# A change to a kernel

A Trainium2 kernel in raw Bass. Each change is traced through the code before it is run; then its result is given, and at the end why.

## The inputs

From the reference program:

~~~python
kernel_name = 'mk_hybrid_d1_jaxref_r8_64d692'
~~~

The reference program's inputs, by name, type and shape:

~~~text
L0_attn_a_x: float32 [16, 256, 128]
L0_attn_a_wq: float32 [128, 128]
L0_attn_a_bq: float32 [128]
L0_attn_a_wk: float32 [128, 128]
L0_attn_a_bk: float32 [128]
L0_attn_a_wv: float32 [128, 128]
L0_attn_a_bv: float32 [128]
L0_attn_a_wo: float32 [128, 128]
L0_attn_a_bo: float32 [128]
L0_attn_b_W_qkv: float32 [128, 384]
L0_attn_b_b_qkv: float32 [384]
L0_attn_b_W_proj: float32 [128, 128]
L0_attn_b_b_proj: float32 [128]
L0_ffn_Wr: float32 [128, 8]
L0_ffn_Wg: float32 [8, 128, 512]
L0_ffn_Wu: float32 [8, 128, 512]
L0_ffn_Wd: float32 [8, 512, 128]
~~~

## The kernel

This version passes the check below. Parts that the changes do not touch are left out, as marked.

~~~python
import math
import struct
from contextlib import ExitStack
import concourse.bass as bass
from concourse import mybir
F32 = mybir.dt.float32
BF16 = mybir.dt.bfloat16
I32 = mybir.dt.int32
ALU = mybir.AluOpType
ACT = mybir.ActivationFunctionType
AX_X = mybir.AxisListType.X
P = 128
B, T, D = 16, 256, 128
H, HD = 16, 8
NBLK = B * T // P
TERMS = 6
ROWS = TERMS * HD
E, HID = 8, 512
HB = HID // P
G = 2
HALF = NBLK // 2
SIZE = (16, 16)
BASE = (0, SIZE[0])
QUADS = (SIZE[0] // 4, SIZE[1] // 4)
TILES = 2 * NBLK + E - 1
OWN = 2 * SIZE[0] + E - 1
EARLY = 2 * SIZE[0] - E + 1
PART = SIZE[1] // 2
OWN_A = 2 * (SIZE[0] + PART) + E - 1
CST_DESC, CST_TILE, CST_HEAD, CST_TRIU = 0, E, E + TILES, E + TILES + P
CST_COLS = CST_TRIU + P
FETCH = 3
EPS = 1e-5
NEG = -3.0e38
MINUS_ONES = struct.unpack("<f", bytes([0x80, 0xBF, 0x80, 0xBF]))[0]
DEPTH_SCALE = float(12.0 ** -0.5)
PCH = 23
MASKED = B - 2
POS = [8 * (h // 8) + 4 * (h % 2) + (h % 8) // 2 for h in range(H)]
RING = 3
RSQRT_MAGIC = float(0x5F3759DF)
def blocks(n):
    return NBLK * (n // G) + BASE[n % G]
def quads(n):
    return blocks(n) // 4
def after(eng, sem, value):
    if isinstance(value, int) and value <= 0:
        return
    eng.wait_ge(sem, value)
class Layer:
    pass
def build(nc, A, out):
    with ExitStack() as ctx:
        def sb(name, shape, dt=F32):
            return ctx.enter_context(nc.sbuf_tensor(name, shape, dt))
        def psum(name):
            return ctx.enter_context(nc.psum_tensor(name, [P, 512], F32))
        def sem(name):
            return ctx.enter_context(nc.semaphore(name))
        def dram(name, shape, dt=F32):
            return nc.dram_tensor(name, shape, dt, kind="Internal").ap()
        psS = [psum("psS0"), psum("psS1")]
        psT = [psum("psT0"), psum("psT1")]
        psO = [psum("psO0"), psum("psO1")]
        psM = psum("psM")
        psN = psum("psN")
        psY = [psN, psO[0]]
        x = sb("x", [P, NBLK, D])
        cst = sb("cst", [P, CST_COLS])
        mean_rstd = sb("mean_rstd", [P, NBLK, 2])
        bn6 = sb("bn6", [P, NBLK, 6])
        nwt = sb("nwt", [P, 3, NBLK])
        ident = sb("ident", [P, P])
        identb = sb("identb", [P, P], BF16)
        trib = sb("trib", [P, P], BF16)
        tritb = sb("tritb", [P, P], BF16)
        ones_row = sb("ones_row", [1, T])
        xs = sb("xs", [P, 2, D])
        xT = [sb(f"xT{r}", [P, T]) for r in range(RING)]
        qk = sb("qk", [P, 2, T])
        rest = sb("rest", [P, 2, T])
        part = sb("part", [P, 2, 3, T], BF16)
        qst = [sb(f"qst{r}", [P, 8, T], BF16) for r in range(RING)]
        kst = [sb(f"kst{r}", [P, 8, T], BF16) for r in range(RING)]
        vp = [sb(f"vp{r}", [P, 2, H * 32 + 16]) for r in range(RING)]
        mx3 = sb("mx3", [P, 2, 3, 8])
        mxu = sb("mxu", [P, 2, 2, 8])
        mrow = sb("mrow", [8, 2, T], BF16)
        pT = sb("pT", [P, 8, 512])
        oT = sb("oT", [P, 2, T])
        rden = sb("rden", [P, H])
        on = sb("on", [P, D])
        onT = sb("onT", [P, D])
# ... lines 94 to 98 left out
        prow = sb("prow", [1, 8, H])
        half = sb("half", [1, 2, H])
        scb = [sb(f"scb{r}", [P, 2, H]) for r in range(RING)]
        neg_shift = [sb(f"neg_shift{r}", [8, 2]) for r in range(RING)]
# ... lines 103 to 106 left out
        def gathered(g, pair):
            return pT_rows[:, pair, :] if g == 0 else xn[:, pair, :]
        triu = sb("triu", [P, P], BF16)
        onesb = sb("onesb", [P, P], BF16)
# ... lines 111 to 154 left out
        s_lnA = sem("s_lnA")
        s_const = sem("s_const")
        s_const_dve = sem("s_const_dve")
        s_chain = sem("s_chain")
        s_ln = [sem("s_ln0"), sem("s_ln1"), sem("s_ln2"), sem("s_ln3")]
# ... lines 160 to 177 left out
        def link(ins):
            chain[0] += 1
            ins.then_inc(s_chain, 1)
            nc.vector.wait_ge(s_chain, chain[0])
        SEMS = ["w", "w_vo", "wp", "bcol_ps", "bcol", "xs", "xT_ps", "xT", "qk_ps", "qk", "split", "scr_w", "stack",
# ... lines 183 to 187 left out
        def layer(tag, causal):
            L = Layer()
            L.tag, L.causal = tag, causal
            L.s = {n: sem(f"{tag}_{n}") for n in SEMS}
            L.w_in = sb(f"w_in{tag}", [P, 4, D])
            L.w_perm = sb(f"w_perm{tag}", [P, 2, D])
            L.b_in, L.b_perm = b_in, b_perm
            L.b_wide = sb(f"b_wide{tag}", [P, 2, D])
            L.b_col = sb(f"b_col{tag}", [P, 2])
            L.pe_hook = L.act_hook = L.dve_hook = L.pool_hook = L.sp_hook = None
            return L
        LA = layer("A", True)
        LB = layer("B", False)
        LB.s["pT"] = LB.s["exp"]
        def heads_of(v):
            return v[:, :, 0:32 * H].rearrange("p k (h c) -> p k h c", c=32)
        def kcols(L):
            return 384 if L.causal else 512
        def pe_setup(pe, L):
            s = L.s
            pe.wait_ge(s["wp"], 4)
            pe.wait_ge(s_const_dve, 2)
            for o in range(2):
                last = nc.tensor.matmul(psM[:, o:o + 1], L.b_perm[0:1, o, :], ones_row[0:1, 0:1],
                                        start=(o == 0), stop=True, skip_group_check=True)
            last.then_inc(s["bcol_ps"], 1)
        def pe_xT(pe, L, j):
            s = L.s
            after(pe, s["xs"], j + 1)
            if not L.causal:
                after(pe, s["bc"], 2 * (j - 1))
                after(pe, s["row"], 4 * j)
            after(pe, s["v"], j - 2)
            after(pe, s["qk"], 2 * j)
            after(pe, s["bcol"], 1)
            after(pe, s["v_ps"], j - 4)
            for k in range(2):
                last = nc.tensor.transpose(psM[:, k * P:(k + 1) * P], xs[:, k, :], ident[:])
            last.then_inc(s["xT_ps"], 1)
        def pe_qk(pe, L, j):
            s = L.s
            after(pe, s["xT"], j + 1)
            for o in range(2):
                last = nc.tensor.matmul(psM[:, o * T:(o + 1) * T], L.w_perm[:, o, :], xT[j % 3][:],
                                        start=(o == 0), stop=True, skip_group_check=True)
            last.then_inc(s["qk_ps"], 1)
        def pe_qsum(pe, L, j):
            s = L.s
            after(pe, s["col"], 4 * j + 2)
            after(pe, s["v"], j - 1)
            after(pe, s["bc"], 2 * (j - 1))
            nc.tensor.matmul(psM[:, 0:T], head_ones, absq[:],
                             start=True, stop=True, skip_group_check=True).then_inc(s["qsum_ps"], 1)
        def pe_rows(pe, L, j):
            s = L.s
            after(pe, s["col"], 4 * j + 4)
            after(pe, s["qsum"], j + 1)
            for i in range(4):
                last = nc.tensor.transpose(psM[0:1, i * P:(i + 1) * P], st[:, i:i + 1], ident[:])
            last.then_inc(s["row_ps"], 1)
        def pe_step(pe, L, j, c, P_, V_, S_, T_, O_):
# ... lines 249 to 252 left out
            def pv_quad(b, r, q):
# ... lines 254 to 260 left out
                for kb in range(2):
                    for i in range(4):
# ... lines 263 to 267 left out
                        else:
                            dst, src = (0, T), (T, 2 * T)
                        o0, v0 = region * T, 32 * h + 16 * (1 - pair)
                        last = nc.tensor.matmul(psO[0][32 * i:32 * i + 32, o0 + dst[0]:o0 + dst[1]],
                                                vp[r][:, kb, v0:v0 + 32], pT[:, h % 8, src[0]:src[1]],
                                                start=(q == 0 and kb == 0), stop=(pair == 1 and kb == 1),
                                                skip_group_check=True)
                last.then_inc(s["PV"], 1)
            def out_transposes(qb):
                for q in range(2):
                    last = nc.tensor.transpose(psN[:, q * P:(q + 1) * P], oT[:, q, qb * P:(qb + 1) * P], ident[:])
                last.then_inc(s["tO_ps"], 1)
            def out_transpose_on(qb):
                after(pe, s["on"], 2 * bO + qb + 1)
                nc.tensor.transpose(psN[:, 0:P], on[:], ident[:]).then_inc(s["onT_ps"], 1)
            def out_project(qb):
                after(pe, s["onT"], 2 * bO + qb + 1)
                nc.tensor.matmul(psN[:, P:2 * P], onT[:], L.w_in[:, 3, :], start=True, stop=True).then_inc(s["y"], 1)
            def max_transposes(b, u):
                for qb in range(2):
                    src = mxu if L.causal else mx3
                    last = nc.tensor.transpose((psM, psN)[u][0:8, qb * P:(qb + 1) * P], src[:, u, qb, :], ident[:])
                last.then_inc(s["mT"], 1)
            for h in range(H):
                par, t = h % 2, h // 2
                r64 = slice(64 * par, 64 * par + ROWS)
                m64 = slice(64 * (1 - par), 64 * (1 - par) + ROWS + 2)
                def scores(half):
                    ps, q_, k_ = psS[par], qst[rS], kst[rS]
                    q0 = slice(half * P, half * P + P)
                    n = P if L.causal and half == 0 else T
                    c0 = (P if L.causal else T) * half
                    return nc.tensor.matmul(ps[:, c0:c0 + n], q_[r64, t, q0], k_[r64, t, 0:n],
                                            start=(half == 0), stop=True, skip_group_check=True)
                def scores_t(half):
                    ps, q_, k_ = psT[1 - par], qst[rT], kst[rT]
                    q0 = P if L.causal and half == 1 else 0
                    c0 = T * half
                    return nc.tensor.matmul(ps[:, c0:c0 + T - q0], k_[m64, t, half * P:half * P + P], q_[m64, t, q0:T],
                                            start=(half == 0 or not L.causal), stop=True, skip_group_check=True)
                if S_:
                    if h == 0:
                        after(pe, s["stack"], 64 * (bS + 1))
                    after(pe, s["mx"], 16 * bS + h - 1)
                    last_s = scores(0)
                if T_:
                    if h % 8 == 0:
                        after(pe, s["mrow"], 32 * (2 * bT + h // 8 + 1))
                    after(pe, s["exp"], 16 * bT + h - 1)
                    last_t = scores_t(0)
                if S_:
                    last_s = scores(1)
                if T_:
                    last_t = scores_t(1)
                    if L.causal and bT >= MASKED:
                        diag = psT[1 - par][:, 0:3 * P].rearrange("p (a k) -> p a k", a=3)[:, 0:3:2, :]
                        last_t = nc.tensor.matmul(diag, identb[:], tritb[:].unsqueeze(1).to_broadcast([P, 2, P]),
                                                  start=False, stop=True, skip_group_check=True)
                    last_t.then_inc(s["ST"], 1)
                if S_ and L.causal:
                    last_s = nc.tensor.matmul(psS[par][:, 0:3 * P].rearrange("p (a k) -> p a k", a=3)[:, 0:3:2, :],
                                              identb[:], trib[:].unsqueeze(1).to_broadcast([P, 2, P]),
                                              start=False, stop=True, skip_group_check=True)
                if S_:
                    last_s.then_inc(s["S"], 1)
                if T_ and h in (5, 9, 13):
                    pv_quad(bT, rT, (h - 5) // 4)
                if h == 1:
                    if T_:
                        after(pe, s["mxu"] if L.causal else s["mx"], (2 if L.causal else 16) * (bT + 1))
                        after(pe, s["x1"], 2 * bO)
                        max_transposes(bT, 1)
                    if O_:
                        pv_quad(bO, rO, 3)
                if h == 1 and S_ and not L.causal:
                    after(pe, s["pool"], PCH * (j - 1))
                    after(pe, s["v"], bS)
                    after(pe, s["row"], 4 * j if P_ else 4 * min(j, B))
                    nc.tensor.matmul(psM[:, 0:2 * H], ones_row[0:1, 0:P],
                                     prow[0:1, 0:2, :].rearrange("p a h -> p (a h)"),
                                     start=True, stop=True, skip_group_check=True)
                    for u in range(2):
                        last = nc.tensor.matmul(psM[0:8, 2 * H + u:2 * H + u + 1],
                                                prow[0:1, 2, 8 * u:8 * u + 8], ones_row[0:1, 0:1],
                                                start=False, stop=True, skip_group_check=True)
                    last.then_inc(s["bc_ps"], 1)
                if h == (2 if L.causal else 3) and P_:
# ... lines 355 to 357 left out
                if h == 12 and V_:
# ... lines 359 to 366 left out
                    for k in range(2):
                        last = nc.tensor.matmul(psM[:, k * P:(k + 1) * P], xT[rS][:, k * P:(k + 1) * P],
                                                L.w_in[:, 2, :], start=(k == 0), stop=True, skip_group_check=True)
                    last.then_inc(s["v_ps"], 1)
                if h == 14 and P_ and not L.causal:
# ... lines 372 to 401 left out
        def act_setup(act, L):
            act.wait_ge(L.s["bcol_ps"], 1)
            nc.scalar.activation(L.b_col[:], psM[:, 0:2], ACT.Copy).then_inc(L.s["bcol"], 1)
            act.wait_ge(L.s["bcol"], 1)
        def act_xT(act, L, j):
            after(act, L.s["xT_ps"], j + 1)
            after(act, L.s["v_ps"], j - 2)
            nc.scalar.activation(xT[j % 3][:], psM[:, 0:T], ACT.Copy).then_inc(L.s["xT"], 1)
        def act_qk(act, L, j, o):
            s = L.s
            after(act, s["qk_ps"], j + 1)
            after(act, s["split"], 4 * j)
            if not L.causal:
                after(act, s["col"], 4 * j)
            nc.scalar.activation(qk[:, o, :], psM[:, o * T:(o + 1) * T], ACT.Identity,
                                 bias=L.b_col[:, o:o + 1]).then_inc(s["qk"], 1)
        def act_abs(act, L, j):
            after(act, L.s["qk"], 2 * j + 2)
            after(act, L.s["qsum_ps"], j)
            nc.scalar.activation(absq[:], qk[:, 0, :], ACT.Abs).then_inc(L.s["col"], 1)
        def act_sum(act, L, j, i):
            s = L.s
            after(act, s["row_ps"], j)
            after(act, s["col"], 4 * j)
            src = (qk[:, 0, :], qk[:, 1, :], xT[j % 3][:])[i - 1]
            if i == 3:
                after(act, s["xT"], j + 1)
            nc.scalar.activation(junk[:, i - 1, :], src, ACT.Square if i == 1 else ACT.Abs,
                                 accum_out=st[:, i:i + 1]).then_inc(s["col"], 1)
        def act_step(act, L, j, c, P_, V_, S_, T_, O_):
# ... lines 432 to 435 left out
            def split_copy(i):
                after(act, s["qk"], 2 * (j + 1))
                after(act, s["scr_w"], 96 * j)
                after(act, s["split"], 4 * j + 2 * i)
                src = qk if i == 0 else rest
                nc.scalar.activation(part[:, :, i, :], src[:], ACT.Copy).then_inc(s["split"], 1)
            def high_max(b, u, ring):
                after(act, s["mT"], 2 * b + u + 1)
                after(act, s["mscr"], 16 * (2 * b + u))
                if L.causal:
                    nc.scalar.activation(mrow[0:8, 0, :], (psM, psN)[u][0:8, 0:T], ACT.Copy).then_inc(s["m1"], 1)
                else:
                    after(act, s["bc"], 2 * (b + 1))
                    nc.scalar.activation(mrow[0:8, 0, :], (psM, psN)[u][0:8, 0:T], ACT.Identity,
                                         bias=neg_shift[ring][0:8, u:u + 1]).then_inc(s["m1"], 1)
            def evac_oT(b):
                after(act, s["PV"], 4 * b + 4)
                after(act, s["tO_ps"], 2 * b)
                nc.scalar.activation(oT[:], psO[0][:].rearrange("p (a t) -> p a t", a=2),
                                     ACT.Copy).then_inc(s["oT"], 1)
            def evac_onT(qb):
                after(act, s["onT_ps"], 2 * bO + qb + 1)
                after(act, s["y"], 2 * bO + qb)
                nc.scalar.activation(onT[:], psN[:, 0:P], ACT.Copy).then_inc(s["onT"], 1)
            for h in range(H):
# ... lines 461 to 476 left out
                if T_:
# ... lines 478 to 480 left out
                    if L.causal:
                        nc.scalar.activation(pT[:, g % 8, 0:cols], psT[g % 2][:, 0:cols], ACT.Exp,
                                             scale=float(HD) ** -0.5).then_inc(s["exp"], 1)
                    else:
                        i = POS[g]
                        r = (c - 3) % 3
                        nc.scalar.activation(pT[:, g % 8, 0:cols], psT[g % 2][:, 0:cols], ACT.Exp,
                                             scale=scb[r][:, 0, i:i + 1],
                                             bias=scb[r][:, 1, i:i + 1]).then_inc(s["exp"], 1)
# ... lines 490 to 495 left out
        def dve_setup(dve, L):
            s = L.s
            dve.wait_ge(s["w"], 16 * 4)
            for o in range(2):
                nc.vector.tensor_copy(L.w_perm[:, o, :].rearrange("p (a t i) -> p a t i", a=2, t=8),
                                      L.w_in[:, o, :].rearrange("p (t a i) -> p a t i", a=2, t=8)).then_inc(s["wp"], 1)
                nc.vector.tensor_copy(L.b_perm[:, o, :].rearrange("p (a t i) -> p a t i", a=2, t=8),
                                      L.b_in[:, o, :].rearrange("p (t a i) -> p a t i", a=2, t=8)).then_inc(s["wp"], 1)
        def dve_xs(dve, L, j):
            after(dve, L.s["xT_ps"], j)
            for k in range(2):
                blk = 2 * j + k
                ins = nc.vector.tensor_scalar(xs[:, k, :].unsqueeze(1), x[:, bass.ds(blk, 1), :],
                                              mean_rstd[:, bass.ds(blk, 1), 0:1].rearrange("p a b -> p (a b)"),
                                              mean_rstd[:, bass.ds(blk, 1), 1:2].rearrange("p a b -> p (a b)"),
                                              ALU.subtract, ALU.mult)
            ins.then_inc(L.s["xs"], 1)
        def dve_seed(dve, L, b):
            s = L.s
            after(dve, s["pool"], PCH * b + 2)
            nc.vector.tensor_scalar(prow[0:1, 6, :].bitcast(I32), prow[0:1, 4, :].bitcast(I32), 1, None,
                                    ALU.logical_shift_right).then_inc(s["seed"], 1)
            after(dve, s["seed"], 2 * b + 1)
            nc.vector.tensor_scalar(prow[0:1, 7, :].bitcast(I32), prow[0:1, 6, :].bitcast(I32), -1.0,
                                    RSQRT_MAGIC, ALU.mult, ALU.add).then_inc(s["seed"], 1)
        def dve_qmax(dve, L, j):
            after(dve, L.s["qsum_ps"], j + 1)
            after(dve, L.s["row_ps"], j)
            nc.vector.tensor_reduce(st[:, 0:1], psM[:, 0:T], AX_X, ALU.max).then_inc(L.s["qsum"], 1)
# ... lines 525 to 537 left out
        def dve_step(dve, L, j, c, P_, V_, S_, T_, O_):
# ... lines 539 to 541 left out
            C_ = not L.causal and 0 <= j - 1 < B
            def split_rest(i):
                after(dve, s["qk"], 2 * (j + 1))
                after(dve, s["split"], 4 * j + 2 * i + 1)
                o = part[:, :, 2, :] if i else rest[:]
                nc.vector.tensor_tensor(out=o, in0=rest[:] if i else qk[:], in1=part[:, :, i, :],
                                        op=ALU.subtract).then_inc(s["split"], 1)
            def low_max(b, u, ring):
                after(dve, s["m1"], 2 * b + u + 1)
                shift = 0.0 if L.causal else neg_shift[ring][0:8, u:u + 1]
                nc.vector.scalar_tensor_tensor(out=mrow[0:8, 1, :], in0=(psM, psN)[u][0:8, 0:T], scalar=shift,
                                               in1=mrow[0:8, 0, :], op0=ALU.add,
                                               op1=ALU.subtract).then_inc(s["m2"], 1)
            def normalise(qb):
                after(dve, s["tO_ps"], 2 * bO + qb + 1)
                after(dve, s["onT_ps"], 2 * bO + qb)
                o4 = psN[:, 0:2 * P].rearrange("p (m a c) -> p m a c", a=2, c=2 * HD)
                den = rden[:].rearrange("p (m a) -> p m a", a=2)
                nc.vector.reciprocal(den, o4[:, :, :, HD]).then_inc(s["rden"], 1)
                after(dve, s["rden"], 2 * bO + qb + 1)
                nc.vector.tensor_tensor(out=on[:].rearrange("p (a m c) -> p m a c", a=2, c=HD), in0=o4[:, :, :, 0:HD],
                                        in1=den.unsqueeze(3).to_broadcast([P, 8, 2, HD]),
                                        op=ALU.mult).then_inc(s["on"], 1)
            def residual(qb):
                after(dve, s["y"], 2 * bO + qb + 1)
                after(dve, s["xb"], bO + 1)
                blk = x[:, bass.ds(2 * bO + qb, 1), :]
                nc.vector.tensor_tensor(out=blk, in0=blk, in1=psN[:, P:2 * P].unsqueeze(1),
                                        op=ALU.add).then_inc(s["x1"], 1)
            for h in range(H):
# ... lines 572 to 577 left out
                if S_:
# ... lines 579 to 587 left out
                    nc.vector.tensor_reduce(mx3[:, u, 0:n, pos:pos + 1].rearrange("p a b -> p (a b)"),
                                            psS[h % 2][:, 0:kcols(L)].rearrange("p (a k) -> p a k", a=n),
                                            AX_X, ALU.max).then_inc(s["mx"], 1)
                if h == 0 and P_:
# ... lines 592 to 633 left out
        def pool_xb(pool, L, j):
            after(pool, L.s["xs"], j + 1)
            two = x[:, 2 * j:2 * j + 2, :]
            nc.gpsimd.tensor_tensor(out=two, in0=two, in1=L.b_wide[:, 1, :].unsqueeze(1).to_broadcast([P, 2, D]),
                                    op=ALU.add).then_inc(L.s["xb"], 1)
        def pool_chain(pool, L, b):
# ... lines 640 to 654 left out
            for n, (o, a, b_, op) in enumerate(ops):
                if n > 0:
                    after(pool, s["pool"], PCH * b + n)
                if n == 6:
                    after(pool, s["seed"], 2 * (b + 1))
                nc.gpsimd.tensor_tensor(out=o, in0=a, in1=b_, op=op).then_inc(s["pool"], 1)
        def pool_split(pool, L, j):
            s = L.s
            nothing = zero[:, 0:1].unsqueeze(2).to_broadcast([P, 2, T])
            after(pool, s["qk"], 2 * (j + 1))
            after(pool, s["scr_w"], 96 * j)
            for n, (o, a, b_, op) in enumerate(((part[:, :, 0, :], qk[:], nothing, ALU.add),
                                                (rest[:], qk[:], part[:, :, 0, :], ALU.subtract),
                                                (part[:, :, 1, :], rest[:], nothing, ALU.add),
                                                (part[:, :, 2, :], rest[:], part[:, :, 1, :], ALU.subtract))):
                if n > 0:
                    after(pool, s["split"], 4 * j + n)
                nc.gpsimd.tensor_tensor(out=o, in0=a, in1=b_, op=op).then_inc(s["split"], 1)
        def pool_step(pool, L, j, c, P_, V_, S_, T_, O_):
            s = L.s
# ... lines 675 to 677 left out
            if P_:
# ... lines 679 to 681 left out
                if L.causal and j == 0:
                    for r in range(RING):
                        nc.gpsimd.memset(vp[r][:], 0.0).then_inc(s_mset, 1)
                    pool.wait_ge(s_mset, RING)
                    for r in range(RING):
                        nc.gpsimd.memset(heads_of(vp[r])[:, :, :, 16 + HD:17 + HD], 1.0).then_inc(s_mset, 1)
            if not L.causal and 0 <= j - 1 < B:
                pool_chain(pool, L, j - 1)
# ... lines 690 to 695 left out
            if L.causal and T_:
                for h in range(H):
                    after(pool, s["exp"], 16 * bT + h + 1)
                    if bT < MASKED:
                        d = pT[:, (h ^ 1) % 8, 0:384].rearrange("p (a k) -> p a k", a=3)[:, 0:3:2, :]
                        nc.gpsimd.affine_select(out=d, in_=d, compare_op=ALU.is_ge, fill=0.0, base=0,
                                                pattern=[[0, 2], [1, P]], channel_multiplier=-1).then_inc(s["pT"], 1)
                    if L.pool_hook:
                        L.pool_hook(pool, j, h + 1)
        def sp_terms(sp, L, b, o):
# ... lines 706 to 715 left out
            else:
                sp.dma_start(scr_part[1, :, 0:3:2, :], k3[:, 0:1, :].to_broadcast([P, 2, T])).then_inc(s["scr_w"], 16)
                sp.dma_start(scr_part[1, :, 1:4:2, :], k3[:, 0:2, :]).then_inc(s["scr_w"], 16)
                sp.dma_start(scr_part[1, :, 4:6, :], k3[:, 1:3, :]).then_inc(s["scr_w"], 16)
        def sp_stack(sp, L, b, o):
            s, r = L.s, b % 3
            if o == 0:
                after(sp, s["scr_w"], 96 * (b + 1))
                after(sp, s["ST"], 16 * (b - 2))
                after(sp, s_mset, 2 * RING)
            st = (qst, kst)[o]
            for par in range(2):
                sp.dma_start(st[r][64 * par:64 * par + ROWS, :, :],
                             scr_part[o, 64 * par:64 * par + 64].rearrange("(t i) r q -> (i r) t q", t=8)
                             ).then_inc(s["stack"], 16)
        def sp_step(sp, L, j, c, P_, V_, S_, T_, O_):
            s = L.s
            bS, bT = j - 2, j - 3
            def max_rows(b, u, r):
                after(sp, s["m2"], 2 * b + u + 1)
                after(sp, s["mrow"], 32 * (2 * b + u))
                sp.dma_start(scr_m[u], mrow[:]).then_inc(s["mscr"], 16)
                after(sp, s["mscr"], 16 * (2 * b + u + 1))
                for par in range(2):
                    sp.dma_start(qst[r][64 * par + ROWS:64 * par + ROWS + 2, 4 * u:4 * u + 4, :],
                                 scr_m[u, 4 * par:4 * par + 4].rearrange("t k q -> k t q")).then_inc(s["mrow"], 16)
            def beside(point):
                if L.sp_hook:
                    L.sp_hook(sp, j, point)
# ... lines 745 to 759 left out
        def pipeline(step, eng, L, first=0):
            def flags(j):
                return [0 <= j < B] + [0 <= j - d < B for d in (2, 2, 3, 4)]
            for j in range(first, B + 4):
                step(eng, L, j, j % 3, *flags(j))
        def dve_ln_moments(dve, lo, hi):
            for k in range(lo, hi):
                ins = nc.vector.bn_stats(bn6[:, k, :], x[:, k, :])
            link(ins)
            for k in range(lo, hi):
                ins = nc.vector.bn_aggr(mean_rstd[:, k, :], bn6[:, k, :])
            link(ins)
        def dve_ln_stats(dve, lo, hi, done):
            dve_ln_moments(dve, lo, hi)
            dve_ln_root(lo, hi, done)
        def dve_ln_root(lo, hi, done):
            ve, y, a = (nwt[:, i, lo:hi] for i in range(3))
            link(nc.vector.tensor_scalar(ve, mean_rstd[:, lo:hi, 1], EPS, None, ALU.add))
            rsqrt(ve, y, a)
            nc.vector.tensor_copy(mean_rstd[:, lo:hi, 1], y).then_inc(done, 1)
        def rsqrt(v, y, a):
            link(nc.vector.tensor_scalar(a.bitcast(I32), v.bitcast(I32), 1, None, ALU.logical_shift_right))
            link(nc.vector.tensor_scalar(y.bitcast(I32), a.bitcast(I32), -1.0, RSQRT_MAGIC, ALU.mult, ALU.add))
            for _ in range(3):
                link(nc.vector.scalar_tensor_tensor(out=a, in0=y, scalar=-0.5, in1=y, op0=ALU.mult, op1=ALU.mult))
                link(nc.vector.tensor_tensor(out=a, in0=a, in1=v, op=ALU.mult))
                link(nc.vector.scalar_tensor_tensor(out=y, in0=a, scalar=1.5, in1=y, op0=ALU.add, op1=ALU.mult))
        def tiles_done(p, l, count):
            return 16 * (l * ((TILES + 1 - p) // 2) + (count + 1 - p) // 2)
        def ffn_over(eng, l):
            eng.wait_ge(f_sem["y"], TILES * (l + 1))
            for i in range(2):
                eng.wait_ge(f_st[i], tiles_done(i, l, TILES))
        LG_COPIES = (0, 1, 3, 4)
        def logit_bank(n, i):
            return psO[0] if n % G == 1 and i < QUADS[1] - 1 else psO[1]
        def token_bank(n, i):
            return psO[1] if n % G == 1 and i == QUADS[1] - 1 else psM
        def count_bank(n):
            return psO[1] if n % G == 1 else psM
        AHEAD = TILES - 10
        AHEAD_XS = (AHEAD, AHEAD + 2)
        AHEAD_XT = (AHEAD + 1, AHEAD + 6)
        AHEAD_QK = (AHEAD + 2, AHEAD + 7)
        AHEAD_ABS = (AHEAD + 3, AHEAD + 8)
        AHEAD_QSUM = (AHEAD + 4, AHEAD + 9)
        AHEAD_ROWS = (AHEAD + 5, AHEAD + 10)
        ROUTE_LN, ROUTE_T, ROUTE_PICK, ROUTE_CNT, ROUTE_BASE, ROUTE_SLOT = 0, 1, 2, 3, 4, 5
# ... lines 808 to 821 left out
        def dve_tokens(dve, n, lo, hi):
            for k in range(lo, hi):
                nc.vector.tensor_scalar(xn[:, k, :], x[:, k, :], mean_rstd[:, k, 0:1], mean_rstd[:, k, 1:2],
                                        ALU.subtract, ALU.mult).then_inc(r_sem["xn"], 1)
        def pe_tokens(pe, n, i):
            g, r = n % G, r_sem
            pe.wait_ge(r["xn"], blocks(n) + 4 * i + 4)
            if i > 0:
                pe.wait_ge(r["T"], quads(n) + i)
            for m in range(4):
                last = nc.tensor.transpose(token_bank(n, i)[:, m * P:(m + 1) * P],
                                           xn[:, BASE[g] + 4 * i + m, :], ident[:])
            last.then_inc(r["T_ps"], 1)
        def pe_logits(pe, n, i):
            r = r_sem
            pe.wait_ge(r["T"], quads(n) + i + 1)
            for m in range(4):
                k = 4 * i + m
                last = nc.tensor.matmul(logit_bank(n, i)[:, E * k:E * k + E], xnT[i % 4][:, m * P:(m + 1) * P], wr[:],
                                        start=True, stop=True, skip_group_check=True)
            last.then_inc(r["lg_ps"], 1)
# ... lines 843 to 873 left out
        def act_tokens(act, n, i):
            r = r_sem
            act.wait_ge(r["T_ps"], quads(n) + i + 1)
            after(act, r["lg_ps"], quads(n) + max(i - 3, 0))
            nc.scalar.activation(xnT[i % 4][:], token_bank(n, i)[:], ACT.Copy).then_inc(r["T"], 1)
        def act_weights(act, n):
            r = r_sem
            act.wait_ge(r["d12"], n + 1)
            size = SIZE[n % G]
            nc.scalar.activation(e1[:, 0:size], v12[:, 2, 0:size], ACT.Exp).then_inc(r["e12"], 1)
# ... lines 884 to 898 left out
        def dve_counts(dve, n):
            r = r_sem
            dve.wait_ge(r["cnt_ps"], n + 1)
            size = SIZE[n % G]
            nc.vector.tensor_copy(counts[:, 0:size + 2, :].rearrange("p k e -> p (k e)"),
                                  count_bank(n)[:, 0:(size + 2) * E]).then_inc(r["cnt"], 1)
            dve.wait_ge(r["cnt"], n + 1)
        def dve_logits(dve, n, lo, hi, count):
            r = r_sem
            dve.wait_ge(r["lg_ps"], quads(n) + hi)
            c0, c1 = 4 * E * lo, 4 * E * hi
            nc.vector.tensor_copy(lg[:].rearrange("p k e -> p (k e)")[:, c0:c1],
                                  logit_bank(n, hi - 1)[:, c0:c1]).then_inc(r["lg"], 1)
            dve.wait_ge(r["lg"], count)
        def dve_route(dve, l, k):
# ... lines 914 to 956 left out
        def dve_picked(dve, n):
            size = SIZE[n % G]
            nc.vector.tensor_tensor(out=pickb[:, 0:size, :], in0=pick[0][:, 0:size, :], in1=pick[1][:, 0:size, :],
                                    op=ALU.add).then_inc(r_sem["pickb"], 1)
            nc.vector.tensor_tensor(out=v12[:, 2, 0:size], in0=v12[:, 1, 0:size], in1=v12[:, 0, 0:size],
                                    op=ALU.subtract).then_inc(r_sem["d12"], 1)
# ... lines 963 to 971 left out
            def each(a):
                return a.unsqueeze(1).to_broadcast(shape)
# ... lines 974 to 1045 left out
            def passed(end, lo, hi):
                n_ = hi - lo
                link(nc.vector.tensor_tensor(
                    out=cmpt[:, 0:n_, :], in0=ends[0:1, end, :].unsqueeze(1).to_broadcast([1, n_, E]),
                    in1=cst[0:1, CST_TILE + lo:CST_TILE + hi].unsqueeze(2).to_broadcast([1, n_, E]), op=ALU.is_le))
                link(nc.vector.tensor_reduce(tef[:, lo:hi], cmpt[:, 0:n_, :], AX_X, ALU.add))
            def tables(lo, hi):
                e = tef[:, lo:hi]
                link(nc.vector.tensor_scalar(e, e, float(E - 1), float(P), ALU.min, ALU.mult))
                nc.vector.tensor_copy(te_row[:, lo:hi], e)
                link(nc.vector.tensor_scalar(tem[:, lo:hi], e, float(HB), None, ALU.mult))
                nc.vector.tensor_copy(te[:, lo:hi], tem[:, lo:hi]).then_inc(r["slots"], 1)
# ... lines 1058 to 1077 left out
        def pool_scatter(pool, n, pair):
            g, k, i = n % G, pair // 2, pair % 2
            if pair == 0:
                pool.wait_ge(r_sem["slots"], 2 * n + 1)
            nc.gpsimd.indirect_dma_start(
                xg, bass.IndirectOffsetOnAxis(ap=slot[g][:, i, k:k + 1], axis=0),
                xn[:, BASE[g] + k, :], None).then_inc(r_scat[g], 16)
# ... lines 1085 to 1117 left out
        def dve_add_expert(g, k, i):
            blk = x[:, BASE[g] + k, :]
            nc.vector.scalar_tensor_tensor(out=blk, in0=gathered(g, 2 * k + i), scalar=wgt[g][:, i, k:k + 1],
                                           in1=blk, op0=ALU.mult, op1=ALU.add).then_inc(r_sem["x"], 1)
        def dve_combine_0(dve, l, k):
            if k % 4 == 0:
                dve.wait_ge(r_gat[k // 4], 16 * 8 * (l + 1))
            dve_add_expert(0, k, 0)
            dve.wait_ge(r_sem["x"], 2 * (NBLK * l + k) + 1)
            dve_add_expert(0, k, 1)
        def dve_combine_1(dve, l, q):
            dve.wait_ge(r_gat[QUADS[0] + q], 16 * 8 * (l + 1))
            for i in range(2):
                for k in range(4 * q, 4 * q + 4):
                    dve_add_expert(1, k, i)
                dve.wait_ge(r_sem["x"], 2 * blocks(2 * l + 1) + 8 * q + 4 * (i + 1))
        def tile_loop(step, eng, l, before=None, behind=None):
            for k in range(TILES + 3):
                if before is not None:
                    before(eng, l, k)
                step(eng, l, k, k % 2)
                if behind is not None:
                    behind(eng, l, k)
        def live(k, d):
            return 0 <= k + d < TILES
        def expert(eng, l, t):
            if t == EARLY:
                eng.wait_ge(r_sem["slots"], 4 * l + 4)
            return eng.value_load(te[0:1, t:t + 1], min_val=0, max_val=(E - 1) * HID)
        def pe_tile(pe, l, k, p):
            f, n0 = f_sem, l * TILES
            def tokens(t):
# ... lines 1150 to 1152 left out
                for b in range(2 if l == 0 else 0):
# ... lines 1154 to 1159 left out
                    if t == AHEAD_ROWS[b] + 2:
                        after(pe, LB.s["row"], 4 * (b + 1))
                nc.tensor.transpose(psM[:, 0:P], xin[i][:], ident[:]).then_inc(f["T_ps"], 1)
            if k == 0:
                tokens(0)
# ... lines 1165 to 1199 left out
        def act_tile(act, l, k, p):
            f, n0 = f_sem, l * TILES
            def tokens(t):
                after(act, f["T_ps"], n0 + t + 1)
                after(act, f["u"], n0 + t - FETCH + 1)
                nc.scalar.activation(xTt[(n0 + t) % FETCH][:], psM[:, 0:P], ACT.Copy).then_inc(f["xT"], 1)
# ... lines 1206 to 1209 left out
            if live(k, 0):
                after(act, f["g"], n0 + k + 1)
                after(act, f["h"], n0 + k - 1)
                nc.scalar.activation(sg[p][:], psS[p][:], ACT.Silu).then_inc(f["silu"], 1)
            if live(k, 2):
                tokens(k + 2)
# ... lines 1216 to 1221 left out
        def dve_tile(dve, l, k, p):
            f, n0 = f_sem, l * TILES
            if live(k, -3):
                after(dve, f["y_ps"], n0 + k - 2)
                after(dve, f_st[1 - p], tiles_done(1 - p, l, k - 3))
                nc.vector.tensor_copy(ysb[1 - p][:], psY[1 - p][:, 0:P]).then_inc(f["y"], 1)
            if live(k, 0):
                after(dve, f["silu"], n0 + k + 1)
                after(dve, f["u"], n0 + k + 1)
                after(dve, f["y_ps"], n0 + k - 2)
                nc.vector.tensor_tensor(out=hT[(n0 + k) % FETCH][:].rearrange("p a c -> p (a c)"), in0=sg[p][:],
                                        in1=psT[p][:], op=ALU.mult).then_inc(f["h"], 1)
        def sp_gate(sp, l, t):
            n = l * TILES + t
            if t == EARLY:
                sp.wait_ge(r_sem["slots"], 4 * l + 4)
            row0 = sp.value_load(te_row[0:1, t:t + 1], min_val=0, max_val=(E - 1) * P)
            after(sp, f_sem["g"], n - FETCH + 1)
            sp.dma_start(wgc[n % FETCH][:], A["L0_ffn_Wg"].rearrange("e c h -> (e c) h")[bass.ds(row0, P), :]
                         ).then_inc(f_wg[n % FETCH], 16)
            after(sp, f_sem["u"], n - FETCH + 1)
            sp.dma_start(wuc[n % FETCH][:], A["L0_ffn_Wu"].rearrange("e c h -> (e c) h")[bass.ds(row0, P), :]
                         ).then_inc(f_wu[n % FETCH], 16)
        def sp_load(sp, l, t):
            n = l * TILES + t
            after(sp, f_sem["T_ps"], n - FETCH + 1)
            sp.dma_start(xin[n % FETCH][:], xg[t * P:(t + 1) * P, :]).then_inc(f_ld[n % FETCH], 16)
        def sp_tile(sp, l, k, p):
            if live(k, 3):
                sp_load(sp, l, k + 3)
            if live(k, 2):
                sp_gate(sp, l, k + 2)
            if live(k, -3):
                row0 = (k - 3) * P
                after(sp, f_sem["y"], l * TILES + k - 2)
                sp.dma_start(eo[row0:row0 + P, :], ysb[1 - p][:]).then_inc(f_st[1 - p], 16)
        block = ctx.enter_context(nc.Block())
        def load_layer(sp, L, weights, biases):
            for i, (w, b) in enumerate(zip(weights, biases)):
                done = L.s["w"] if i < 2 else L.s["w_vo"]
                sp.dma_start(L.w_in[:, i, :], w).then_inc(done, 16)
                row_ = b.rearrange("(a n) -> a n", a=1)
                sp.dma_start(L.b_in[0:1, i, :] if i < 2 else L.b_wide[:, i - 2, :],
                             row_ if i < 2 else row_.to_broadcast([P, D])).then_inc(done, 16)
        def sp_ffn(sp, l):
            def dispatched(g):
                sp.wait_ge(r_scat[g], 16 * 2 * SIZE[g] * (l + 1))
# ... lines 1269 to 1285 left out
        FIRST_SCATTERS = [(16, h) for h in range(6, H + 1, 2)]
        FIRST_SCATTERS += [(17, h) for h in range(1, H + 1) if h % 3 > 0]
        FIRST_SCATTERS += [(18, h) for h in range(1, H + 1) if h % 4 > 0]
        def pool_beside(l):
            s = (LA, LB)[l].s
            def hook(pool, j, h):
# ... lines 1292 to 1304 left out
                if l == 1 and j in (14, 15) and h == H:
                    pool.wait_ge(s_ln[2], 1)
                    for k in range((j - 14) * SIZE[0] // 2, (j - 13) * SIZE[0] // 2):
                        nc.gpsimd.tensor_scalar(xn[:, k, :], x[:, k, :], mean_rstd[:, k, 0:1], mean_rstd[:, k, 1:2],
                                                ALU.subtract, ALU.mult).then_inc(r_sem["xn"], 1)
                if l == 1 and j in (17, 18) and h == 0:
                    for i in range(H):
                        pool.wait_ge(s["exp"], 16 * (j - 3) + i + 1)
                        pool_scatter(pool, 2, 16 * (j - 17) + i)
            return hook
        def sp_beside(sp, j, point):
            if j == 5:
# ... lines 1317 to 1319 left out
            if j == 6:
# ... lines 1321 to 1328 left out
                sp.dma_start(LB.b_in[0:1, point, :] if point < 2 else LB.b_wide[:, point - 2, :],
                             row_ if point < 2 else row_.to_broadcast([P, D])).then_inc(done, 16)
                if point == 0:
                    sp.dma_start(wr[:], A["L0_ffn_Wr"]).then_inc(s_wffn, 16)
            if j in (13, 14):
                sp.wait_ge(s_zero, 1)
                part8 = 4 * (j - 13) + point
                t0, t1 = (TILES * part8 // 8, TILES * (part8 + 1) // 8)
                sp.dma_start(xg.rearrange("(t p) d -> p t d", p=P)[:, t0:t1, :],
                             zero[:].unsqueeze(1).to_broadcast([P, t1 - t0, D])).then_inc(s_zfill, 16)
        def pe_beside(l):
            L, n = (LA, LB)[l], 2 * l
            def hook(pe, j, h):
# ... lines 1342 to 1395 left out
                if l == 0 and j == 19 and h == 10:
                    pe.wait_ge(r_sem["slots"], 2)
                    pe.wait_ge(r_sem["T"], quads(1) + 3)
                    pe_setup(pe, LB)
            return hook
        def act_beside(l):
            FIRST = ((14, 15), (15, 0), (15, 1), (15, 4))
            def hook(act, j, h):
# ... lines 1404 to 1413 left out
                if l == 0 and j == 19 and h == 14:
                    act_setup(act, LB)
            return hook
        def dve_beside(l):
            n = 2 * l
            def hook(dve, j, h):
# ... lines 1420 to 1428 left out
                if l == 0 and j == 1 and h == 15:
                    dve.wait_ge(s_mset, 2 * RING)
                    nc.vector.memset(half[0:1, 0, :], -0.5).then_inc(s_half, 1)
                    nc.vector.memset(half[0:1, 1, :], 1.5).then_inc(s_half, 1)
                    dve.wait_ge(s_cst, 16)
                    nc.vector.memset(onesb[:], 1.0).then_inc(s_half, 1)
# ... lines 1435 to 1483 left out
                if l == 0 and j == 18 and h == 15:
                    dve_setup(dve, LB)
            return hook
        LA.sp_hook = sp_beside
        for l, L in enumerate((LA, LB)):
# ... lines 1489 to 1512 left out
        def _(sp):
            sp.dma_start(x[:, 0:4, :], x_dram[:, 0:4, :]).then_inc(s_xin, 16)
            load_layer(sp, LA, [A["L0_attn_a_w" + c] for c in "qkvo"], [A["L0_attn_a_b" + c] for c in "qkvo"])
            sp.dma_start(x[:, 4:HALF, :], x_dram[:, 4:HALF, :]).then_inc(s_xrest, 16)
            sp.dma_start(x[:, HALF:, :], x_dram[:, HALF:, :]).then_inc(s_xlast, 16)
            sp.dma_start(cst[:], A["const"]).then_inc(s_cst, 16)
            pipeline(sp_step, sp, LA)
            sp_ffn(sp, 0)
            pipeline(sp_step, sp, LB, 2)
            sp_ffn(sp, 1)
            for lo, hi in ((0, HALF),) + tuple((k, k + 4) for k in range(HALF, NBLK, 4)):
                sp.wait_ge(r_sem["x"], 2 * (NBLK + hi))
                sp.dma_start(out_dram[:, lo:hi, :], x[:, lo:hi, :]).then_inc(s_out, 16)
            sp.wait_ge(s_out, 16 * 5)
        @block.gpsimd
        def _(pool):
            nc.gpsimd.memset(ident[:], 0.0).then_inc(s_const, 1)
            nc.gpsimd.memset(trib[:], 0.0).then_inc(s_const, 1)
            nc.gpsimd.memset(tritb[:], 0.0).then_inc(s_const, 1)
            pool.wait_ge(s_const, 3)
            nc.gpsimd.affine_select(out=ident[:], in_=ident[:], compare_op=ALU.not_equal, fill=1.0, base=0,
                                    pattern=[[-1, P]], channel_multiplier=1).then_inc(s_const, 1)
            nc.gpsimd.affine_select(out=trib[:], in_=trib[:], compare_op=ALU.is_ge, fill=NEG, base=0,
                                    pattern=[[-1, P]], channel_multiplier=1).then_inc(s_const, 1)
            nc.gpsimd.affine_select(out=tritb[:], in_=tritb[:], compare_op=ALU.is_ge, fill=NEG, base=0,
                                    pattern=[[1, P]], channel_multiplier=-1).then_inc(s_const, 1)
            for r in range(RING):
                if r == 0:
                    nc.gpsimd.memset(zero[:], 0.0).then_inc(s_zero, 1)
                ins = nc.gpsimd.memset(kst[r][:].rearrange("p t q -> p (t q)").bitcast(F32), MINUS_ONES)
            pipeline(pool_step, pool, LA)
            pool_ffn(pool, 0)
            pool.wait_ge(s_half, 2)
            pipeline(pool_step, pool, LB, 2)
            pool_ffn(pool, 1)
            for pair in range(2 * PART, 2 * SIZE[1]):
                pool_gather(pool, 3, pair)
        @block.scalar
        def _(act):
            act_setup(act, LA)
            pipeline(act_step, act, LA)
            for l in range(2):
                tile_loop(act_tile, act, l, before=act_route)
                act_weights(act, 2 * l + 1)
                if l == 0:
                    ffn_over(act, 0)
                    act.wait_ge(r_sem["x"], 2 * HALF)
                    pipeline(act_step, act, LB, 2)
        @block.vector
        def _(dve):
            nc.vector.memset(ones_row[:], 1.0).then_inc(s_const_dve, 1)
            dve.wait_ge(s_xin, 16)
            dve_ln_stats(dve, 0, 4, s_lnA)
            dve.wait_ge(s_lnA, 1)
            dve.wait_ge(s_const, 6)
            nc.vector.tensor_copy(identb[:], ident[:]).then_inc(s_const_dve, 1)
            dve_setup(dve, LA)
            pipeline(dve_step, dve, LA)
            for l in range(2):
                dve.wait_ge(r_sem["slots"], 4 * l + 2)
                tile_loop(dve_tile, dve, l, before=dve_route, behind=dve_behind)
                if l == 0:
                    pipeline(dve_step, dve, LB, 2)
            dve_route_part(dve, 3, 2)
            for q in range(QUADS[1]):
                dve_combine_1(dve, 1, q)
        @block.tensor
        def _(pe):
            pe.wait_ge(s_const, 6)
            pe_setup(pe, LA)
            pipeline(pe_step, pe, LA)
            for l in range(2):
                s = (LA, LB)[l].s
                pe.wait_ge(s["exp"], 16 * B)
                pe.wait_ge(s["mx"], 16 * B)
                pe.wait_ge(r_sem["slots"], 4 * l + 2)
                pe.wait_ge(LB.s["bcol"], 1)
                tile_loop(pe_tile, pe, l, before=pe_route)
                if l == 0:
                    ffn_over(pe, 0)
                    pipeline(pe_step, pe, LB, 2)
def constants():
    import numpy as np
    c = np.zeros((P, CST_COLS), np.float32)
    c[:, CST_DESC:CST_DESC + E] = E - np.arange(E)
    c[:, CST_TILE:CST_TILE + TILES] = P * np.arange(TILES)
    p = np.arange(P)
    c[:, CST_HEAD:CST_HEAD + P] = p[:, None] // HD == p[None, :] // HD
    c[:, CST_TRIU:CST_TRIU + P] = p[:, None] < p[None, :]
    return c
_INS = ['L0_attn_a_x', 'L0_attn_a_wq', 'L0_attn_a_bq', 'L0_attn_a_wk', 'L0_attn_a_bk', 'L0_attn_a_wv',
        'L0_attn_a_bv', 'L0_attn_a_wo', 'L0_attn_a_bo', 'L0_attn_b_W_qkv', 'L0_attn_b_b_qkv',
        'L0_attn_b_W_proj', 'L0_attn_b_b_proj', 'L0_ffn_Wr', 'L0_ffn_Wg', 'L0_ffn_Wu', 'L0_ffn_Wd']
_OUTS = [((16, 256, 128), 'float32')]
def kernel(**inputs):
# ... lines 1608 to 1610 left out
    from concourse.bass_utils import run_bass_kernel_spmd as _run
    nc = _bacc.Bacc("TRN2", target_bir_lowering=False, num_devices=1)
    arrays, args = {}, {}
    for name in _INS:
        a = _np.ascontiguousarray(inputs[name])
        arrays[f"in_{name}"] = a
        args[name] = nc.dram_tensor(f"in_{name}", a.shape, _mybir.dt.from_np(a.dtype), kind="ExternalInput").ap()
    arrays["in_const"] = constants()
    args["const"] = nc.dram_tensor("in_const", (P, CST_COLS), F32, kind="ExternalInput").ap()
    shape, dtype = _OUTS[0]
    out = nc.dram_tensor("out_0", shape, _mybir.dt.from_np(_np.dtype(dtype)), kind="ExternalOutput").ap()
    build(nc, args, out)
    r = _run(nc, [arrays], core_ids=[0])
    return r.results[0]["out_0"]
~~~

## The check

Each version is built for the chip and then run in the instruction-level simulator with its race detector on. The run must end, and the outputs must be finite and agree with the reference within bounds. A version can fail by a data race, a semaphore race, a deadlock, NaN or inf, wrong values, a read of memory that it has not written, or a refusal by the build. The simulator fills memory that was never written with NaN and refuses most reads of bytes that still belong to an earlier tile. The race detector takes semaphore waits and drains, with what follows from them, as order. Queue order serves between TensorE's matmuls and transposes, except in the row-tile case below; on another engine it does not order a compute instruction's write after an earlier compute instruction's read, whatever the distance. It also counts as data races, when nothing orders them, two engines on one PSUM bank and 32-partition quadrant, reads included; two matmuls from different row tiles of one tiling mode into one bank and quadrant; and two Pool instructions in which different Q7 cores both read or both write the same 16 partitions, the cores being counted from each operand's start partition. A wait on an engine's compute instruction covers its earlier compute instructions. Most reads of SBUF or PSUM bytes last written under another tensor's name are refused, padding included.

## Change 1, to the kernel above

~~~diff
--- before.py
+++ after.py
@@ -10,6 +10,7 @@
 ACT = mybir.ActivationFunctionType
 AX_X = mybir.AxisListType.X
 P = 128
+HALF_P = P // 2
 B, T, D = 16, 256, 128
 H, HD = 16, 8
 NBLK = B * T // P
@@ -72,6 +73,7 @@
         nwt = sb("nwt", [P, 3, NBLK])
         ident = sb("ident", [P, P])
         identb = sb("identb", [P, P], BF16)
+        identx = sb("identx", [P, P], BF16)
         trib = sb("trib", [P, P], BF16)
         tritb = sb("tritb", [P, P], BF16)
         ones_row = sb("ones_row", [1, T])
@@ -206,7 +208,7 @@
         def pe_setup(pe, L):
             s = L.s
             pe.wait_ge(s["wp"], 4)
-            pe.wait_ge(s_const_dve, 2)
+            pe.wait_ge(s_const_dve, 4)
             for o in range(2):
                 last = nc.tensor.matmul(psM[:, o:o + 1], L.b_perm[0:1, o, :], ones_row[0:1, 0:1],
                                         start=(o == 0), stop=True, skip_group_check=True)
@@ -283,6 +285,13 @@
             def out_project(qb):
                 after(pe, s["onT"], 2 * bO + qb + 1)
                 nc.tensor.matmul(psN[:, P:2 * P], onT[:], L.w_in[:, 3, :], start=True, stop=True).then_inc(s["y"], 1)
+            def mask_half(bank, group, half, tri, t0, c0, n):
+                rows = slice(HALF_P * group, HALF_P * group + HALF_P)
+                select = identb if half == group else identx
+                diag = bank[:, 0:3 * P].rearrange("p (a k) -> p a k", a=3)[:, 0:3:2, c0:c0 + n]
+                return nc.tensor.matmul(diag, select[rows, :],
+                                        tri[rows, t0:t0 + n].unsqueeze(1).to_broadcast([HALF_P, 2, n]),
+                                        start=False, stop=True, skip_group_check=True)
             def max_transposes(b, u):
                 for qb in range(2):
                     src = mxu if L.causal else mx3
@@ -320,14 +329,12 @@
                 if T_:
                     last_t = scores_t(1)
                     if L.causal and bT >= MASKED:
-                        diag = psT[1 - par][:, 0:3 * P].rearrange("p (a k) -> p a k", a=3)[:, 0:3:2, :]
-                        last_t = nc.tensor.matmul(diag, identb[:], tritb[:].unsqueeze(1).to_broadcast([P, 2, P]),
-                                                  start=False, stop=True, skip_group_check=True)
+                        last_t = mask_half(psT[1 - par], 1 - par, 0, tritb, HALF_P, 0, HALF_P)
+                        last_t = mask_half(psT[1 - par], 1 - par, 1, tritb, 0, 0, P)
                     last_t.then_inc(s["ST"], 1)
                 if S_ and L.causal:
-                    last_s = nc.tensor.matmul(psS[par][:, 0:3 * P].rearrange("p (a k) -> p a k", a=3)[:, 0:3:2, :],
-                                              identb[:], trib[:].unsqueeze(1).to_broadcast([P, 2, P]),
-                                              start=False, stop=True, skip_group_check=True)
+                    last_s = mask_half(psS[par], par, 0, trib, 0, 0, P)
+                    last_s = mask_half(psS[par], par, 1, trib, 0, HALF_P, HALF_P)
                 if S_:
                     last_s.then_inc(s["S"], 1)
                 if T_ and h in (5, 9, 13):
@@ -1532,10 +1539,14 @@
             pool.wait_ge(s_const, 3)
             nc.gpsimd.affine_select(out=ident[:], in_=ident[:], compare_op=ALU.not_equal, fill=1.0, base=0,
                                     pattern=[[-1, P]], channel_multiplier=1).then_inc(s_const, 1)
-            nc.gpsimd.affine_select(out=trib[:], in_=trib[:], compare_op=ALU.is_ge, fill=NEG, base=0,
-                                    pattern=[[-1, P]], channel_multiplier=1).then_inc(s_const, 1)
-            nc.gpsimd.affine_select(out=tritb[:], in_=tritb[:], compare_op=ALU.is_ge, fill=NEG, base=0,
-                                    pattern=[[1, P]], channel_multiplier=-1).then_inc(s_const, 1)
+            for group in range(2):
+                rows = slice(HALF_P * group, HALF_P * group + HALF_P)
+                pool.wait_ge(s_const, 4 + 2 * group)
+                nc.gpsimd.affine_select(out=trib[rows, :], in_=trib[rows, :], compare_op=ALU.is_ge, fill=NEG, base=0,
+                                        pattern=[[-1, P]], channel_multiplier=1).then_inc(s_const, 1)
+                nc.gpsimd.affine_select(out=tritb[rows, :], in_=tritb[rows, :], compare_op=ALU.is_ge, fill=NEG,
+                                        base=-HALF_P, pattern=[[1, P]], channel_multiplier=-1).then_inc(s_const, 1)
+            pool.wait_ge(s_const, 8)
             for r in range(RING):
                 if r == 0:
                     nc.gpsimd.memset(zero[:], 0.0).then_inc(s_zero, 1)
@@ -1564,8 +1575,10 @@
             dve.wait_ge(s_xin, 16)
             dve_ln_stats(dve, 0, 4, s_lnA)
             dve.wait_ge(s_lnA, 1)
-            dve.wait_ge(s_const, 6)
+            dve.wait_ge(s_const, 8)
             nc.vector.tensor_copy(identb[:], ident[:]).then_inc(s_const_dve, 1)
+            nc.vector.tensor_copy(identx[:, 0:HALF_P], ident[:, HALF_P:P]).then_inc(s_const_dve, 1)
+            nc.vector.tensor_copy(identx[:, HALF_P:P], ident[:, 0:HALF_P]).then_inc(s_const_dve, 1)
             dve_setup(dve, LA)
             pipeline(dve_step, dve, LA)
             for l in range(2):
@@ -1578,7 +1591,7 @@
                 dve_combine_1(dve, 1, q)
         @block.tensor
         def _(pe):
-            pe.wait_ge(s_const, 6)
+            pe.wait_ge(s_const, 8)
             pe_setup(pe, LA)
             pipeline(pe_step, pe, LA)
             for l in range(2):
~~~

### Trace

1. Hunks in order.
 - `HALF_P = 64` is added.
 - A new SBUF tensor `identx` is [128,128] bf16, 256 bytes per partition.
 - `pe_setup` waits `s_const_dve` at 4 instead of 2.
 - A new helper `mask_half` issues a K=64 matmul on one partition half of `identb`/`identx` and `trib`/`tritb`.
 - The T mask on `psT[1 - par]` becomes two matmuls, and so does the S mask on `psS[par]`.
 - Pool builds `trib` and `tritb` in two partition halves, with waits on `s_const` at 4, 6 and 8. `tritb` gets base -64.
 - DVE waits `s_const` at 8 and fills `identx` with two copies. PE waits `s_const` at 8.

2. `identx` and space. Growth is 256 bytes per partition. The total cannot be formed with declarations left out.
 - Writers: `identx[:, 0:HALF_P], ident[:, HALF_P:P]` and `identx[:, HALF_P:P], ident[:, 0:HALF_P]`. Together they fill all 128 columns on all 128 partitions.
 - Result: identx[k,m] is 1 exactly when k and m differ by 64.
 - Reader: PE, after `s_const_dve` 4 in `pe_setup`, which runs before `pipeline(pe_step, pe, LA)`. No byte is read unwritten.

3. `s_const_dve` count. `ones_row` gives 1, `identb` 2, and the `identx` copies 3 and 4, all from DVE and all before `dve_setup`. A value of 4 needs all four. The second `pe_setup(pe, LB)` finds 4 already met. Any increment in the left-out lines is unseen and no verdict is drawn from it.

4. Pool start-up by hand.
 - Three memsets bring 3, `pool.wait_ge(s_const, 3)` holds, and the `ident` select brings 4.
 - Group 0 waits 4 and its two selects bring 6. Group 1 waits 6 and brings 8. Then Pool waits 8.
 - Each wait needs every increment issued so far, so no partial set can meet it.
 - DVE and PE wait for the final 8. Pool waits on no other engine here, so no cycle forms.

5. Could Q7 cores collide, since slices starting at partition 64 give partitions 64 to 79 to core 0? The full-width `ident` select and memsets have core 4 there. The Trainium skill's GPSIMD page says consecutive Pool instructions are no barrier between the cores and that a semaphore wait is needed.
 - Before group 1 the wait at 6 covers the memsets, `ident` and group 0.
 - After group 1 the wait at 8 precedes the full-width memset of `zero`.
 - Inside a group, `trib` and `tritb` start at the same partition, so each core keeps its partitions. No collision remains.

6. Contents of the triangles, with r the row inside a half; the partition term counts from the operand's first partition, which the split with one base for both groups needs. The Trainium skill does not say this for this instruction, though the check counts cores the same way.
 - `trib[64g + r, c]`: r - c >= 0 keeps 0, else NEG. Row 0 keeps column 0 only. Row 63 keeps 0 to 63. Columns 64 to 127 are all NEG.
 - `tritb[64g + r, c]`: c - r - 64 >= 0 keeps 0. Row 0 keeps 64 to 127. Row 63 keeps column 127. Columns 0 to 63 are all NEG.
 - Both groups hold identical copies, so either row group may serve either output half.

7. The selection. out[m,n] gains the sum over k in the row group of select[k,m] * tri[k,n].
 - group 0, half 0: `identb` rows 0 to 63 hit m = 0 to 63.
 - group 0, half 1: `identx` rows 0 to 63 hit m = 64 to 127.
 - group 1, half 0: `identx` rows 64 to 127 hit m = 0 to 63.
 - group 1, half 1: `identb` hits m = 64 to 127.
 Other rows gain zero times a finite NEG, so nothing is added and no NaN arises; -3.0e38 is finite in bf16.

8. S mask values, query m in rows and key c in columns.
 - Half 0, `t0=0, c0=0, n=128`: m = r, masked for c > r, and columns 64 to 127 are all masked. Correct.
 - Half 1, `t0=0, c0=64, n=64`: m = 64 + r, column 64 + c' is masked for c' > r. Columns 0 to 63 stay open. Correct.
 - Middle trip m = 70: r = 6, so keys 71 to 127 are masked.

9. T mask values, key in rows and query in columns.
 - Half 0, `t0=64, c0=0, n=64`: key r, query q is kept for q >= r. Queries 64 to 127 need no mask. Correct.
 - Half 1, `t0=0, n=128`: key 64 + r is kept for q >= 64 + r. Correct.
 Key 127 keeps query 127 alone; key 64 keeps 64 to 127.

10. Shapes and accumulation. The output is [128, 2, n] in blocks 0 and 2 of three 128-column blocks. The moving operand is [64, 2, n] by broadcast, at most 256 columns, in one bank. Both operands start at partition 0 or 64.
 - In S, `scores(0)` with start covers columns 0 to 127; `scores(1)` covers 128 to 383 with clear bits and overwrites.
 - In T, `scores_t(0)` covers 0 to 255 and `scores_t(1)` 256 to 383.
 - Each mask column was therefore written, its bit is set, and `start=False` adds. The Trainium skill's PSUM page gives that rule.

11. Do two row tiles of one mode write one bank, now that the K=128 mask no longer sits between? Scores read `r64`, from 64*par with 48 rows, into `psS[par]`; the mask uses group par with 64 rows. T scores read `m64`, from 64*(1-par) with 50 rows, into `psT[1 - par]`; that mask uses group 1-par.
 - h = 0: S in group 0, bank psS0; T in group 1, psT1.
 - h = 1: S in group 1, psS1; T in group 0, psT0.
 - h = 15 repeats h = 1.
 Every one of these needs a 64-row tile, and each bank sees just one row tile. The same queue and row tile order the mask after its scores.

12. Completion. `last_s` and `last_t` are rebound to the second mask matmul, and the increments sit on it. TensorE matmuls complete in program order by the Trainium skill's TensorE page, so `S` and `ST` still cover both masks. One increment per head stays. With bT at 14 and 15 only the matmul masks; below that the Pool select on `pT` does, unchanged.

13. Left-out lines in `pe_step`, `act_step` and `dve_step` may read `identb`, `trib` or `tritb`. A full-width reader of the altered triangles cannot be excluded; the printed uses are all converted.

14. Weighing. Masks, counts, row tiles and Pool core order all close. The riskiest new access is the half-height select at partition 64, closed by `pool.wait_ge(s_const, 4 + 2 * group)` and the final wait at 8. What remains is the partition origin of that select. The forecast is a pass.

Verdict before the run: it passes the check (chance of passing: 88 in 100).

### Result

The version passed the check. It also gave the right result on a Trainium2 chip.

## Why change 1 passed

A near version failed with a data race:

~~~text
RaceCondition: Serialization hazard (Pool instruction with Q7 core 4 reading SBUF partitions 64-79 then Pool instruction with Q7 core 0 reading SBUF partitions 64-79): the earlier instruction is Pool instruction #9 and engine Pool is only synchronized with Pool instructions through #7 when the current instruction issues; two Q7 cores both reading, or both writing, the same 16 SBUF partitions at the same time can corrupt data and hang the Pool engine (seen on trn2 hardware). Make the Pool engine wait for the earlier instruction's completion before it issues the current one.
Earlier instruction:
[cut]
~~~

From that version to this one:

~~~diff
--- before.py
+++ after.py
@@ -1542,8 +1542,10 @@
             for group in range(2):
                 rows = slice(HALF_P * group, HALF_P * group + HALF_P)
+                pool.wait_ge(s_const, 4 + 2 * group)
                 nc.gpsimd.affine_select(out=trib[rows, :], in_=trib[rows, :], compare_op=ALU.is_ge, fill=NEG, base=0,
                                         pattern=[[-1, P]], channel_multiplier=1).then_inc(s_const, 1)
                 nc.gpsimd.affine_select(out=tritb[rows, :], in_=tritb[rows, :], compare_op=ALU.is_ge, fill=NEG,
                                         base=-HALF_P, pattern=[[1, P]], channel_multiplier=-1).then_inc(s_const, 1)
+            pool.wait_ge(s_const, 8)
             for r in range(RING):
                 if r == 0:
~~~

The place most likely to break was the Pool set-up, where full-width work is followed by selects on partitions 64 to 127. The check's rule counts Q7 cores from each operand's start partition: a memset over all partitions has core 4 on 64-79, while a select on `trib[rows, :]` with rows from 64 has core 0 there. Two such instructions need a wait between them.

`pool.wait_ge(s_const, 4 + 2 * group)` supplies it. At group 1 the value is 6: three memsets, the `ident` select and group 0's two selects, all complete. `pool.wait_ge(s_const, 8)` does the same before the full-width memsets of `zero` and `kst`.

The near version lacked both lines, and its run stopped on "Q7 core 4 reading SBUF partitions 64-79 then Pool instruction with Q7 core 0 reading" them. The later instruction is a select of group 1. The earlier, #9, is likely the full-width `ident` select, the only full-width reader printed before it; the message's pair is cut. "only synchronized with Pool instructions through #7" fits `pool.wait_ge(s_const, 3)`, which covers the three memsets. The wait at 8 guards the next full-width writes; no run shows its absence alone (not run).

The mask matmuls add no row-tile hazard: each uses the row group of its bank's scores, so within the attention heads a score bank sees one row tile.

The trace in hindsight. The forecast was right. Step 5 decided it: it named the core 0 and core 4 clash at partitions 64 to 79 and closed it with the waits at 6 and 8, the lines the near version lacked.

Step 4's counts recount to 3, 4, 6 and 8. Steps 6 to 9 recount: half 0 of T needs no mask on queries 64 to 127, half 1 of S none on keys 0 to 63.

Step 6 rested on a guess, that the select's partition term counts from the operand's first partition; the right values, on the chip too, settle it. Steps 3 and 13 left unseen increments and readers open; the pass settles those.

To carry over. When a Pool instruction is split into partition slices, check each neighbour whose operand starts at another partition for a completion wait between them, since the Q7 cores are counted from the operand's start partition.
